# A change to a kernel

A Trainium2 kernel in raw Bass. Each change is traced through the code before it is run; then its result is given, and at the end why.

## The inputs

From the reference program:

~~~python
kernel_name = 'mk_gps_d2_gnn_r32_f13a30'
~~~

The reference program's inputs, by name, type and shape:

~~~text
x: float32 [3125, 256]
src: int32 [50000]
dst: int32 [50000]
edge_weight: float32 [50000]
L0_gnn_weight: float32 [256, 256]
L0_mix_W_qk: float32 [2, 256, 256]
L0_mix_b_qk: float32 [2, 256]
L0_mix_W_v: float32 [256, 256]
L0_mix_b_v: float32 [256]
L0_mix_gamma: float32 [256]
L0_mix_beta: float32 [256]
L0_ffn_router_w: float32 [32, 256]
L0_ffn_router_b: float32 [32]
L0_ffn_W1: float32 [32, 256, 64]
L0_ffn_b1: float32 [32, 64]
L0_ffn_W2: float32 [32, 64, 256]
L0_ffn_b2: float32 [32, 256]
L1_gnn_W_in: float32 [256, 256]
L1_gnn_b_in: float32 [256]
L1_gnn_W_agg: float32 [3, 256, 256]
L1_gnn_W_self: float32 [3, 256, 256]
L1_gnn_b_hid: float32 [3, 256]
L1_gnn_W_out: float32 [256, 256]
L1_gnn_b_out: float32 [256]
L1_mix_W_qkv: float32 [256, 768]
L1_mix_b_qkv: float32 [768]
L1_mix_W_out: float32 [256, 256]
L1_mix_b_out: float32 [256]
L1_ffn_Wr: float32 [256, 8]
L1_ffn_br: float32 [8]
L1_ffn_W1: float32 [8, 256, 512]
L1_ffn_b1: float32 [8, 512]
L1_ffn_W2: float32 [8, 512, 256]
L1_ffn_b2: float32 [8, 256]
L1_ffn_gamma: float32 [256]
L1_ffn_beta: float32 [256]
~~~

## The kernel

This version passes the check below. Parts that the changes do not touch are left out, as marked.

~~~python
from contextlib import ExitStack
import concourse.bass as bass
from concourse import mybir
F32 = mybir.dt.float32
BF16 = mybir.dt.bfloat16
I32 = mybir.dt.int32
U32 = mybir.dt.uint32
ALU = mybir.AluOpType
ACT = mybir.ActivationFunctionType
AX = mybir.AxisListType.X
P = 128
N, D, E = 3125, 256, 50000
KD = D // P
T = -(-N // P)
TAIL = N - (T - 1) * P
NP = T * P
EC = -(-E // P)
EREST = E - (EC - 1) * P
U = 32
NT = -(-((E + T * (P - 1)) // P) // U) * U
RING = 16
MRING = 8
SLOTS = 4
AHEAD = 4
AW = D + 1
EX, H0 = 32, 64
FT = -(-((N + EX * (P - 1)) // P) // 8) * 8
EX1, H1 = 8, 512
J1 = 2 * H1 // P
EPS = 1e-5
CAPACITY = float(-(-N * 5 // (4 * EX1)))
CH = [(c * 512, min(512, N - c * 512)) for c in range(-(-N // 512))]
CHP = [(c * 512, min(512, NP - c * 512)) for c in range(-(-NP // 512))]
TG = [(0, 8), (8, 8), (16, 6), (22, 3)]
def gps_kernel(nc, x, src, dst, edge_weight, gnn0_W, mix0_Wqk, mix0_bqk, mix0_Wv, mix0_bv, mix0_gamma,
# ... lines 36 to 38 left out
    records_d = nc.dram_tensor("records_d", [P, NT, 3], F32).ap()
    rows_d = nc.dram_tensor("rows_d", [NP, D], F32).ap()
    xs_d = nc.dram_tensor("xs_d", [FT * P, D], F32).ap()
    ys_d = nc.dram_tensor("ys_d", [FT * P, D], F32).ap()
    with ExitStack() as ctx:
        def sb(name, shape, dt=F32):
            return ctx.enter_context(nc.sbuf_tensor(name, shape, dt))
        sems = {}
        def sem(name):
            if name not in sems:
                sems[name] = ctx.enter_context(nc.semaphore(name))
            return sems[name]
# ... lines 51 to 55 left out
        accF = sb("accF", [P, (T + 1) * AW])
# ... lines 57 to 82 left out
        banks = [ctx.enter_context(nc.psum_tensor(f"bank{i}", [P, 512], F32)) for i in range(8)]
        def cols(a, n):
            return small[:, a:a + n]
# ... lines 86 to 92 left out
        top = cols(528, 96)
# ... lines 94 to 96 left out
        EP = EC + 1
# ... lines 98 to 101 left out
        EQ = EP // 4
# ... lines 103 to 117 left out
        f_x = accF[:, 0:1024].rearrange("p (s n) -> p s n", s=4)
# ... lines 119 to 121 left out
        f_row, f_exp = accF[0:3 * EX, 2816:2944], top[0:3 * EX, 0:FT]
# ... lines 123 to 127 left out
        f_y = accF[:, 1536:2560].rearrange("p (s n) -> p s n", s=4)
# ... lines 129 to 140 left out
        WT = oh[:, :, :].rearrange("p a b -> p (a b)").rearrange("p (w k n) -> p w k n", w=2, k=KD)
# ... lines 142 to 145 left out
        s_v, s_k2, s_k4, s_q2, s_junk = (gF[:, i * D:(i + 1) * D] for i in range(2, 7))
# ... lines 147 to 153 left out
        def pt(ap):
            return ap.rearrange("(t p) d -> p t d", p=P)
        def kp(ap):
            return ap.rearrange("(k p) n -> p k n", p=P)
        def row(ap):
            return ap.rearrange("(a n) -> a n", a=1)
        def tw(t):
            return P if t < T - 1 else TAIL
        @block.sync
        def _(sp):
# ... lines 164 to 191 left out
            sp.wait_ge(sem("acc_zero"), 1)
            xs_flat = xs_d.rearrange("(p a) d -> p (a d)", p=P)
            q = FT * D // 4
            for i in range(4):
                sp.dma_start(xs_flat[:, i * q:(i + 1) * q], accF[:, 0:q]).then_inc(sem(f"f_stored{i}"), 16)
            sp.wait_ge(sem("expert_table"), 1)
            for i in range(3):
                sp.dma_start(f_b[EX * i:EX * (i + 1), 0:D], ffn0_b2).then_inc(sem("f_biases"), 16)
                sp.dma_start(f_b[EX * i:EX * (i + 1), D:D + H0], ffn0_b1).then_inc(sem("f_biases"), 16)
            sp.wait_ge(sem("tokens_scattered"), 16 * T)
            def load_tile(n, s):
                e = sp.value_load(eidx[32:33, bass.ds(n, 1)], min_val=0, max_val=EX - 1)
                f = sem(f"f_loaded{s % 4}")
                sp.dma_start(f_x[:, s % 4, :], xs_d[bass.ds(n * P, P), :]).then_inc(f, 16)
                sp.dma_start(f_w1[:, s % 4], ffn0_W1[bass.ds(e, 1)].rearrange("a (k p) n -> p (a k) n", p=P)).then_inc(f, 16)
                sp.dma_start(f_w2[:, s, :], ffn0_W2[bass.ds(e, 1)].rearrange("a p n -> (a p) n")).then_inc(f, 16)
            for s in range(4):
                load_tile(s, s)
            with sp.Fori(0, FT // 8 - 1) as it:
                for s in range(4, 12):
                    sp.wait_ge(sem("f_h_done"), it * 8 + (s - 1))
# ... lines 213 to 233 left out
            sp.wait_ge(sem("lin_taken"), 7 * T)
            sp.dma_start(top[:, 64:80].rearrange("p (k e) -> p k e", e=EX1), kp(ffn1_Wr)).then_inc(sem("wr_loaded"), 16)
            sp.dma_start(rowb[0:1, 512:520], row(ffn1_br)).then_inc(sem("wr_loaded"), 16)
            sp.wait_ge(sem("experts_chosen"), 1)
# ... lines 238 to 240 left out
            for k in range(2):
                e = sp.value_load(eidx[0:1, k:k + 1], min_val=0, max_val=EX1 - 1)
                sp.dma_start(W1c[:, k], ffn1_W1[bass.ds(e, 1)].rearrange("a (k p) n -> p (a k) n", p=P)).then_inc(w, 16)
                sp.dma_start(W2c[:, k * J1 // 2:(k + 1) * J1 // 2, :],
                             ffn1_W2[bass.ds(e, 1)].rearrange("a (j p) n -> p (a j) n", p=P)).then_inc(w, 16)
                sp.dma_start(colb[:, k * J1 // 2:(k + 1) * J1 // 2],
                             ffn1_b1[bass.ds(e, 1)].rearrange("a (j p) -> p (a j)", p=P),
                             allow_slow_non_contiguous=True).then_inc(w, 16)
                sp.dma_start(rowb[0:1, k * D:(k + 1) * D], ffn1_b2[bass.ds(e, 1)]).then_inc(w, 16)
            for c in range(9):
                sp.wait_ge(sem("out_ready"), c + 1)
# ... lines 252 to 259 left out
        def _(pool):
            c = sem("consts")
            nc.gpsimd.iota(iota[:, :], pattern=[[1, P]], base=0, channel_multiplier=0,
                           allow_small_or_imprecise_dtypes=True).then_inc(c, 1)
            pool.wait_ge(c, 1)
            nc.gpsimd.iota(iotaT, pattern=[[1, NT]], base=0, channel_multiplier=0,
                           allow_small_or_imprecise_dtypes=True).then_inc(c, 1)
            pool.wait_ge(c, 2)
            nc.gpsimd.iota(rowid[:, :], pattern=[[0, 1]], base=0, channel_multiplier=1,
                           allow_small_or_imprecise_dtypes=True).then_inc(c, 1)
            nc.gpsimd.memset(ones[:, :], 1.0).then_inc(c, 1)
            nc.gpsimd.memset(ident[:, :], 0.0).then_inc(c, 1)
            pool.wait_ge(c, 5)
            nc.gpsimd.affine_select(out=ident[:, :], in_=ident[:, :], compare_op=ALU.not_equal, fill=1.0, base=0,
                                    pattern=[[-1, P]], channel_multiplier=1).then_inc(c, 1)
# ... lines 275 to 278 left out
            def fill(h, j):
                nc.gpsimd.tensor_copy(idx[:, 8 * h:8 * h + 8], addr[:, bass.ds(j, 8)]).then_inc(copied, 1)
                nc.gpsimd.tensor_copy(srt[:, 8 * h:8 * h + 8, :], edge[:, bass.ds(j, 8), :]).then_inc(copied, 1)
            def scatter(u, rows_n, part):
                pool.indirect_dma_start(records_d.rearrange("p t c -> (p t) c"),
                                        bass.IndirectOffsetOnAxis(ap=idx[0:rows_n, u:u + 1], axis=0),
                                        srt[0:rows_n, u, :], None).then_inc(sem(f"sort_part{part}"), 16)
            pool.wait_ge(sem("recs_empty"), 1)
            for q in (1, 2, 3):
                pool.dma_start(records_d[:, NT * (q - 1) // 3:NT * q // 3], recs[:, NT * (q - 1) // 3:NT * q // 3, :])\
                    .then_inc(sem(f"sort_part{q}"), 16)
            for q in (1, 2, 3):
                pool.wait_ge(sem(f"sort_part{q}"), 16)
            pool.wait_ge(sem("edge_slots"), 1)
            fill(0, 0)
            with pool.Fori(0, EC // U) as it:
                for q in range(4):
                    if q == 3:
                        pool.wait_ge(sem("edge_slots"), it + 2)
                    pool.wait_ge(sem(f"sort_part{(q + 1) % 4}"), it * 128 + (128 if q == 3 else 16))
                    fill((q + 1) % 4, it * U + 8 * q + 8)
                    pool.wait_ge(copied, it * 8 + (2 * q + 2))
                    pool.sem_inc(sem("sort_turn"))
                    for u in range(8 * q, 8 * q + 8):
                        scatter(u, P, q)
            pool.wait_ge(copied, 8 * (EC // U) + 2)
            for u in range(EC % U):
                scatter(u, P if u < EC % U - 1 else EREST, 0)
            def gathers(a):
                pool.wait_ge(sem("rows_stored"), 16 * len(TG) * (a + 1))
                with pool.Fori(0, NT // U) as it:
                    for q in range(U // 8):
                        pool.wait_ge(sem("gather_idx"), it * (U // 8) + (a * NT // 8 + q + 1))
                        for u in range(8 * q, 8 * q + 8):
                            if u % 4 == 0:
                                pool.wait_ge(sem("product"), it * U + (a * NT + u + 4 + U - RING))
                                pool.sem_inc(sem("gather_turn"))
                            pool.indirect_dma_start(g[:, u % RING, 0:D], None, rows_d,
                                                    bass.IndirectOffsetOnAxis(ap=idx[:, u:u + 1], axis=0))\
                                .then_inc(sem(f"gathered{u % RING}"), 16)
                pool.wait_ge(sem("product"), U + (a + 1) * NT)
                pool.sem_inc(sem("agg_gathered"))
            gathers(0)
            for s in range(4):
                pool.wait_ge(sem(f"f_stored{s}"), 16)
            pool.wait_ge(sem("pos_ready"), 1)
            for t in range(T):
                pool.indirect_dma_start(xs_d, bass.IndirectOffsetOnAxis(ap=posI[0:tw(t), t:t + 1], axis=0),
                                        rows[0:tw(t), t, :], None).then_inc(sem("tokens_scattered"), 16)
            for s in range(4):
                pool.wait_ge(sem(f"f_stored{s}"), 16 + 16 * FT // 4)
            for t in range(T):
                pool.indirect_dma_start(vals[0:tw(t), t, :], None, ys_d,
                                        bass.IndirectOffsetOnAxis(ap=posI[0:tw(t), t:t + 1], axis=0))\
                    .then_inc(sem("tokens_back"), 16)
            for a in range(1, 4):
                gathers(a)
        @block.scalar
        def _(act):
            step = [0]
            def link(ins):
                step[0] += 1
                ins.then_inc(sem("act_step"), 1)
                act.wait_ge(sem("act_step"), step[0])
            def sqrt_of(k):
                act.wait_ge(sem("var_ready"), k + 1)
                nc.scalar.sqrt(ln[:, 1, :], ln[:, 0, :]).then_inc(sem("sqrt_ready"), 1)
            def take_transposed(s, dest, relu=False, rows_stage=None):
                for t in range(T + 2):
                    if t < T:
                        act.wait_ge(sem("tr_done"), s * T + t + 1)
                        nc.scalar.activation(dest[:, :, t * P:(t + 1) * P],
                                             banks[t % 2][:, 0:2 * P].rearrange("p (k n) -> p k n", k=KD),
                                             ACT.Relu if relu else ACT.Copy).then_inc(sem("tr_taken"), 1)
                    if rows_stage is not None and t >= 2:
                        act.wait_ge(sem("lin_done"), rows_stage * T + t - 1)
                        nc.scalar.copy(rows[:, t - 2, :], banks[4 + t % 2][:, 0:D]).then_inc(sem("lin_taken"), 1)
                        act.wait_ge(sem("lin_taken"), rows_stage * T + t - 1)
                        act.sem_inc(sem("rows_ready"), 1)
            def take_linearT(first, chunks, dest, bias):
                for e in range(KD):
                    for c, (a, n) in enumerate(chunks):
                        i = e * len(chunks) + c
                        act.wait_ge(sem("lt_done"), first + i + 1)
                        nc.scalar.activation(dest[:, e, a:a + n], banks[2 + i % 2][:, 0:n], ACT.Identity,
                                             bias=bias[:, e:e + 1]).then_inc(sem("lt_taken"), 1)
            def indices(a, it, parts):
                for q in parts:
                    act.wait_ge(sem("product"), it * U + (a * NT + 8 * q + 8))
                    nc.scalar.copy(idx[:, 8 * (q % 4):8 * (q % 4) + 8], recs[:, bass.ds(it * U + 8 * q, 8), 0])\
                        .then_inc(sem("gather_idx"), 1)
            def link_loop(ins, name, k, n, i):
                ins.then_inc(sem(name), 1)
                act.wait_ge(sem(name), k * n + (i + 1))
            def mix_first(k):
                act.wait_ge(sem("m_kv_done"), k + 1)
                nc.scalar.copy(s_x, xT[:, :, bass.ds(k * P, P)]).then_inc(sem("m_x"), 1)
                act.wait_ge(sem("m_proj"), k + 1)
                link_loop(nc.scalar.activation(s_junk, banks[2][:, 0:D], ACT.Copy, accum_out=m1[:, 0:1]), "m_link", k, 3, 0)
                link_loop(nc.scalar.mul(m1[:, 1:2], m1[:, 0:1], -1.0 / D), "m_link", k, 3, 1)
                nc.scalar.activation(s_k2, banks[2][:, 0:D], ACT.Square, bias=m1[:, 1:2],
                                     accum_out=m1[:, 2:3]).then_inc(sem("m_square"), 1)
                nc.scalar.copy(s_v, banks[2][:, D:2 * D]).then_inc(sem("m_v"), 1)
                act.wait_ge(sem("m_scale"), k + 1)
                link_loop(nc.scalar.mul(s_k2, s_k2, m1[:, 4:5]), "m_link", k, 3, 2)
                nc.scalar.square(s_k4, s_k2).then_inc(sem("m_k4"), 1)
            def mix_second(k):
                act.wait_ge(sem("n_mixed"), k + 1)
                act.wait_ge(sem("n_scale"), k + 1)
                nc.scalar.copy(s_x, xT[:, :, bass.ds(k * P, P)]).then_inc(sem("n_x"), 1)
                act.wait_ge(sem("n_proj"), k + 1)
                link_loop(nc.scalar.activation(s_junk, banks[2][:, 0:D], ACT.Copy, accum_out=m1[:, 0:1]), "n_alink", k, 3, 0)
# ... lines 391 to 396 left out
                act.wait_ge(sem("n_qT"), k + 1)
                nc.scalar.copy(s_q2T, banks[0][:, 0:D].rearrange("p (k n) -> p k n", k=KD)).then_inc(sem("n_qT_taken"), 1)
            def self_rows(l, k):
                act.wait_ge(sem("self_taken"), k + (l * T + 1))
                nc.scalar.copy(s_h, hT[:, :, bass.ds(k * P, P)]).then_inc(sem("self_x"), 1)
            def beside(l, k):
                if l > 0:
                    self_rows(l, k)
                if l == 0:
                    mix_first(k)
                elif l == 1:
                    mix_second(k)
            def layer(l):
                last = NT // U - 1
                indices(l + 1, 0, (0, 1))
                with act.Fori(0, last) as it:
                    indices(l + 1, it, (2, 3))
                    beside(l, it * 2)
                    indices(l + 1, it, (4, 5))
                    beside(l, it * 2 + 1)
                indices(l + 1, last, (2, 3))
                beside(l, last * 2)
# ... lines 419 to 433 left out
            for k in range(KD):
                act.wait_ge(sem("wqT_done"), k + 1)
                nc.scalar.copy(WqT[:, k, :], banks[k][:, 0:D]).then_inc(sem("wqT_taken"), 1)
            act.wait_ge(sem("mx_done"), KD + 1)
            for k in range(KD):
                nc.scalar.copy(Mx[:, k, :], banks[2 + k][:, 0:D]).then_inc(sem("mx_taken"), 1)
            nc.scalar.copy(rowb[0:1, 256:512], banks[6][0:1, 0:D]).then_inc(sem("mx_taken"), 1)
            act.wait_ge(sem("rwT_done"), 1)
            nc.scalar.copy(rwT, banks[0][:, 0:2 * EX].rearrange("p (k n) -> p k n", k=KD)).then_inc(sem("rwT_taken"), 1)
            act.wait_ge(sem("recs_loaded"), 16)
            with act.Fori(0, NT // U) as it:
# ... lines 445 to 455 left out
            act.dma_start(colb[:, 10:12], mix1_bqkv[2 * D:3 * D].rearrange("(k p) -> p k", p=P), allow_slow_non_contiguous=True).then_inc(w, 16)
            def take_xT(n, b):
                act.wait_ge(sem("f_xt_done"), n + 1)
                act.wait_ge(sem("f_h_done"), n + 1)
                nc.scalar.copy(f_xT[:, b], banks[b][:, 0:2 * P].rearrange("p (k n) -> p k n", k=KD))\
                    .then_inc(sem("f_xt_taken"), 1)
            def take_h(n, b):
                act.wait_ge(sem("f_h_done"), n + 3)
                act.wait_ge(sem("f_o_done"), n + 1)
                nc.scalar.activation(f_h[:, b, :], banks[2 + b][0:H0, 0:P], ACT.Relu).then_inc(sem("f_h_taken"), 1)
            take_xT(0, 0)
            take_xT(1, 1)
            take_h(0, 0)
            def store_tile(n, s):
                act.wait_ge(sem("f_y_ready"), n + 3)
                act.dma_start(ys_d[bass.ds(n * P, P), :], f_y[:, s, :]).then_inc(sem(f"f_stored{s}"), 16)
            with act.Fori(0, FT // 8 - 1) as it:
                for s in range(8):
                    take_xT(it * 8 + (s + 2), s % 2)
                    take_h(it * 8 + (s + 1), (s + 1) % 2)
                    store_tile(it * 8 + s, s % 4)
            for n in range(FT - 8, FT):
                if n + 2 < FT:
                    take_xT(n + 2, n % 2)
                if n + 1 < FT:
                    take_h(n + 1, (n + 1) % 2)
                store_tile(n, n % 4)
            for w in range(2):
                act.wait_ge(sem("WT_done"), w + 1)
                for k in range(KD):
                    nc.scalar.copy(WT[:, w, k, :], banks[k][:, 0:D]).then_inc(sem("WT_taken"), 1)
            act.wait_ge(sem("fold_done"), 4)
            for k in range(KD):
                nc.scalar.copy(Was[:, 0, k, :], banks[2 + k][:, :]).then_inc(sem("fold_taken"), 1)
                nc.scalar.copy(Wvo[:, k, :], banks[4 + k][:, 0:D]).then_inc(sem("fold_taken"), 1)
            nc.scalar.copy(rowb[0:1, 768:1024], banks[7][0:1, 0:D]).then_inc(sem("fold_taken"), 1)
            sqrt_of(2)
            take_transposed(2, xT)
            for l in range(3):
                if l == 1:
# ... lines 496 to 498 left out
                    for k in range(KD):
                        nc.scalar.copy(kvT[:, k, :], banks[k][:, 0:D]).then_inc(sem("kvT_taken"), 1)
                    act.wait_ge(sem("m2_done"), 1)
                    for k in range(KD):
                        nc.scalar.copy(kv[:, k, :], banks[2 + k][:, 0:D]).then_inc(sem("m2_taken"), 1)
                layer(l)
                take_transposed(3 + l, hT, relu=True, rows_stage=4 + l if l < 2 else None)
            sqrt_of(3)
            take_transposed(6, xT)
            act.wait_ge(sem("rt_exp1"), 1)
            nc.scalar.activation(top[0:1, 16:24], top[0:1, 8:16], ACT.Exp).then_inc(sem("rt_exp1d"), 1)
            act.wait_ge(sem("rt_exp2"), 1)
            nc.scalar.activation(top[0:1, 16:24], top[0:1, 8:16], ACT.Exp).then_inc(sem("rt_exp2d"), 1)
            act.wait_ge(sem("rt_exp3"), 1)
            nc.scalar.activation(top[0:1, 50:52], top[0:1, 48:50], ACT.Exp).then_inc(sem("rt_exp3d"), 1)
            act.wait_ge(sem("w_ffn1"), 160)
            i = 0
            for c in range(9):
# ... lines 517 to 525 left out
        def _(dve):
            step = [0]
            V = nc.vector
            def link(ins):
                step[0] += 1
                ins.then_inc(sem("dve_step"), 1)
                dve.wait_ge(sem("dve_step"), step[0])
            def layer_norm(k, source, dest, ready, after=None):
# ... lines 534 to 543 left out
                for t in range(T + 4):
                    if t < T:
                        V.tensor_scalar(dest[:, t, :], source[:, t, :], mv[:, t, 0:1], ln[:, 2, t:t + 1],
                                        ALU.subtract, ALU.mult).then_inc(sem(ready), 1)
                    if after and t >= 4:
                        after(t - 4)
            def newton(r, v, tmp):
                link(V.tensor_tensor(tmp, r, r, ALU.mult))
                link(V.tensor_tensor(tmp, tmp, v, ALU.mult))
                link(V.tensor_scalar(tmp, tmp, -0.5, 1.5, ALU.mult, ALU.add))
                link(V.tensor_tensor(r, r, tmp, ALU.mult))
# ... lines 555 to 576 left out
            def slots_of(nb, pre, total, k):
                dve.wait_ge(sem("bin_counts"), k + 1)
                link(V.tensor_scalar(cntI[:, 0:nb], total, float(P - 1), None, ALU.add))
                link(V.tensor_scalar(cntI[:, 0:nb], cntI[:, 0:nb], 7, None, ALU.logical_shift_right))
                link(V.tensor_copy(cnt[:, 0:nb], cntI[:, 0:nb]))
                link(V.tensor_tensor_scan(endt[:, 0:nb], ones[:, 0:nb], cnt[:, 0:nb], 0.0, ALU.mult, ALU.add))
                link(V.tensor_tensor(off[:, 0:nb], endt[:, 0:nb], cnt[:, 0:nb], ALU.subtract))
                link(V.tensor_scalar(off[:, 0:nb], off[:, 0:nb], float(P), -1.0, ALU.mult, ALU.add))
                link(V.tensor_tensor(off[:, 0:nb], off[:, 0:nb], pre, ALU.add))
# ... lines 586 to 608 left out
            layer_norm(0, x_sb, rows, "normed")
            V.memset(accF[:, :], 0.0).then_inc(sem("acc_zero"), 1)
            dve.wait_ge(sem("w_block0"), 11 * 16)
            for t in range(T):
# ... lines 613 to 645 left out
            def row_matrices(a, slot, tiles, done):
                m = oh[:, slot:slot + AHEAD, :]
                ins = V.tensor_tensor(m, iota[:, :].unsqueeze(1).to_broadcast([P, AHEAD, P]),
                                      recs[:, tiles, 1].unsqueeze(2).to_broadcast([P, AHEAD, P]), ALU.is_equal)
                if a == 0:
                    ins.then_inc(sem("matrix_01"), 1)
                    dve.wait_ge(sem("matrix_01"), done)
                    ins = V.tensor_tensor(m, m, recs[:, tiles, 2].unsqueeze(2).to_broadcast([P, AHEAD, P]), ALU.mult)
                ins.then_inc(sem("row_matrix"), 1)
            def sum_products(a, it, u):
                if u % AHEAD == 0:
                    row_matrices(a, (u + AHEAD) % MRING, bass.ds(it * U + (u + AHEAD), AHEAD),
                                 it * (U // AHEAD) + (u // AHEAD + 2))
                tile = dve.value_load(bins[:, bass.ds(it * U + u, 1)]).with_bounds(min_val=0, max_val=T)
                if u % 2 == 0:
                    dve.wait_ge(sem("product"), it * U + (a * NT + u + 2 + U))
                dve.wait_ge(sem("summed"), it * U + (a * NT + u + SLOTS))
                to = acc[:, bass.ds(tile, 1), :].rearrange("p a b -> p (a b)")
                V.tensor_tensor(to, to, banks[4 + u % SLOTS][:, 0:AW], ALU.add).then_inc(sem("summed"), 1)
            def start_sums(a):
                dve.wait_ge(sem("rows_stored"), 16 * len(TG) * (a + 1))
                V.memset(g[:, :, D:AW], 1.0).then_inc(sem("g_ones"), 1)
                row_matrices(a, 0, slice(0, AHEAD), 1)
            def take_self(k):
                dve.wait_ge(sem("self_done"), k[1])
                V.tensor_tensor(vals[:, bass.ds(k[0], 1), :].rearrange("p a b -> p (a b)"), banks[3][:, D:2 * D],
                                bcast[:, :], ALU.add).then_inc(sem("self_taken"), 1)
# ... lines 673 to 697 left out
            def link_loop(ins, name, k, n, i):
                ins.then_inc(sem(name), 1)
                dve.wait_ge(sem(name), k * n + (i + 1))
            def layer_sums(l):
                start_sums(l + 1)
                last = NT // U - 1
                with dve.Fori(0, last) as it:
                    for u in range(U):
                        beside(l, it * 2 + u // 16, u % 16)
                        sum_products(l + 1, it, u)
                for u in range(U):
                    if u < 16:
                        beside(l, last * 2, u)
                    sum_products(l + 1, last, u)
                dve.wait_ge(sem("summed"), (l + 2) * NT + SLOTS)
            dve.wait_ge(sem("recs_loaded"), 16)
            for s in range(4):
                dve.wait_ge(sem(f"f_stored{s}"), 16)
            start_sums(0)
            with dve.Fori(0, NT // U) as it:
                for u in range(U):
                    sum_products(0, it, u)
# ... lines 720 to 722 left out
            def take_logits(t):
                dve.wait_ge(sem("lin_done"), 2 * T + t + 1)
                V.tensor_copy(r_lg[:, t, :], banks[4 + t % 2][:, 0:EX]).then_inc(sem("lin_taken"), 1)
# ... lines 726 to 752 left out
            link(V.tensor_scalar(f_exp, f_exp, float(EX - 1), None, ALU.min))
            V.tensor_copy(eidx[32:33, 0:FT], f_exp[32:33, :]).then_inc(sem("expert_table"), 1)
            link(V.tensor_scalar(f_row, ones[0:3 * EX, :], rowid[0:3 * EX, :], None, ALU.mult))
            for i in (1, 2):
# ... lines 757 to 760 left out
            for i in (1, 2):
                for j in range(i, 3):
                    s = slice(EX * j, EX * (j + 1))
                    link(V.tensor_tensor(f_rest[s, :], (f_b if i == 1 else f_rest)[s, :], f_parts[s, :], ALU.subtract))
                    link(V.tensor_copy(f_parts[s, :], f_rest[s, :]))
            dve.sem_inc(sem("f_parts"), 1)
            def select(s, e):
                V.tensor_scalar(f_sel[:, s, :], f_row, e, None, ALU.is_equal).then_inc(sem("f_selected"), 1)
            def take_y(n, s, stored):
                dve.wait_ge(sem("f_o_done"), n + 3)
                dve.wait_ge(sem(f"f_stored{s}"), stored)
                V.tensor_scalar(f_y[:, s, :], banks[4 + s % 2][:, 0:D], 0.0, None, ALU.max)\
                    .then_inc(sem("f_y_ready"), 1)
            for s in range(4):
                select(s, f_exp[:, s:s + 1])
            dve.sem_inc(sem("f_y_ready"), 2)
            with dve.Fori(0, FT // 8 - 1) as it:
                for s in range(8):
                    take_y(it * 8 + s, s % 4, it * 32 + (16 + 16 * (s // 4)))
                    select(s % 4, f_exp[:, bass.ds(it * 8 + (s + 4), 1)])
            for n in range(FT - 8, FT):
                take_y(n, n % 4, 16 + 16 * (n // 4))
                if n + 4 < FT:
                    select(n % 4, f_exp[:, n + 4:n + 5])
            dve.wait_ge(sem("w_gnn1"), 10 * 16)
            for k in range(KD):
# ... lines 787 to 796 left out
            def rows_out(t):
                dve.wait_ge(sem("lin_done"), 3 * T + t + 1)
                V.tensor_tensor(rows[:, t, :], banks[4 + t % 2][:, 0:D], gbias, ALU.add).then_inc(sem("lin_taken"), 1)
                dve.wait_ge(sem("lin_taken"), 3 * T + t + 1)
                dve.sem_inc(sem("rows_ready"), 1)
# ... lines 802 to 844 left out
            dve.wait_ge(sem("wr_loaded"), 32)
            link(V.tensor_tensor(lg, banks[7][0:1, 0:EX1], rowb[0:1, 512:520], ALU.add))
            def softmax8(k):
                link(V.tensor_reduce(s1, lg, AX, ALU.max))
                V.tensor_scalar(e8, lg, s1, None, ALU.subtract).then_inc(sem(f"rt_exp{k}"), 1)
                dve.wait_ge(sem(f"rt_exp{k}d"), 1)
                link(V.tensor_reduce(s1, p8, AX, ALU.add))
                link(V.reciprocal(s2, s1))
                link(V.tensor_scalar(p8, p8, s2, None, ALU.mult))
            softmax8(1)
# ... lines 855 to 861 left out
            softmax8(2)
            link(V.max(out=v8, in_=p8))
            link(V.max_index(out=eidx[0:1, 8:16].bitcast(U32), in_max=v8, in_values=p8))
            link(V.tensor_copy(top[0:1, 56:64], eidx[0:1, 8:16].bitcast(U32)))
            V.tensor_copy(eidx[0:1, 0:8], top[0:1, 56:64]).then_inc(sem("experts_chosen"), 1)
            V.tensor_scalar(top[0:1, 48:50], v8[:, 0:2], v8[:, 0:1], None, ALU.subtract).then_inc(sem("rt_exp3"), 1)
            dve.wait_ge(sem("rt_exp3d"), 1)
            link(V.tensor_reduce(s1, top[0:1, 50:52], AX, ALU.add))
            link(V.reciprocal(s2, s1))
            V.tensor_scalar(top[0:1, 52:54], top[0:1, 50:52], s2, None, ALU.mult).then_inc(sem("gates_ready"), 1)
            dve.wait_ge(sem("gates_spread"), 1)
            link(V.tensor_copy(kinv, banks[7][:, 16:18]))
# ... lines 874 to 910 left out
        def _(pe):
            mm, tr = nc.tensor.matmul, nc.tensor.transpose
            def transpose(s, t):
                pe.wait_ge(sem("normed"), s * T + t + 1)
                if s * T + t >= 2:
                    pe.wait_ge(sem("tr_taken"), s * T + t - 1)
                for k in range(KD):
                    last = tr(banks[t % 2][:, k * P:(k + 1) * P], rows[:, t, k * P:(k + 1) * P], ident[:, :])
                last.then_inc(sem("tr_done"), 1)
            def transposes(s):
                for t in range(T):
                    transpose(s, t)
            def transposes_and_linear(s, s2, source, W, n, bias=None):
                for t in range(T + 2):
                    if t < T:
                        transpose(s, t)
                    if t >= 2:
                        pe.wait_ge(sem("tr_taken"), s * T + t - 1)
                        linear_tile(s2, t - 2, source, W, n, bias)
            def linear_tile(s, t, source, W, n, bias=None):
                pe.wait_ge(sem("lin_taken"), s * T + max(t - 1, 0)) if s or t >= 2 else None
                o = banks[4 + t % 2][:, 0:n]
                if bias is not None:
                    mm(o, ones[0:1, :], bias, start=True, stop=False)
                for k in range(KD):
                    last = mm(o, source[:, k, t * P:(t + 1) * P], W[:, k, 0:n],
                              start=k == 0 and bias is None, stop=k == KD - 1)
                last.then_inc(sem("lin_done"), 1)
            def linear(s, source, W, n, bias=None):
                for t in range(T):
                    linear_tile(s, t, source, W, n, bias)
            def linearT(first, chunks, W):
                for e in range(KD):
                    for c, (a, n) in enumerate(chunks):
                        i = e * len(chunks) + c
                        if first + i >= 2:
                            pe.wait_ge(sem("lt_taken"), first + i - 1)
                        for k in range(KD):
                            last = mm(banks[2 + i % 2][:, 0:n], W[:, k, e * P:(e + 1) * P], xT[:, k, a:a + n],
                                      start=k == 0, stop=k == KD - 1)
                        last.then_inc(sem("lt_done"), 1)
            def bin_counts(nb, k):
                pe.wait_ge(sem("edge_rowtot"), k + 1)
                mm(banks[7][:, 0:nb], tri[:, :], rowtot[:, 0:nb], start=True, stop=True)
                mm(banks[7][:, 32:32 + nb], ones[:, :], rowtot[:, 0:nb], start=True, stop=True)\
                    .then_inc(sem("bin_counts"), 1)
# ... lines 957 to 1000 left out
            def product(a, it, u):
                pe.wait_ge(sem(f"gathered{u % RING}"), it * (16 * U // RING) + (16 * (a * NT // RING + u // RING + 1)))
                if u % AHEAD == 0:
                    pe.wait_ge(sem("row_matrix"), it * (U // AHEAD) + (a * (NT // AHEAD + 1) + u // AHEAD + 1))
                pe.wait_ge(sem("summed"), it * U + (a * NT + u + 1))
                mm(banks[4 + u % SLOTS][:, 0:AW], oh[:, u % MRING, :], g[:, u % RING, :],
                   start=True, stop=True).then_inc(sem("product"), 1)
# ... lines 1008 to 1016 left out
            bin_counts(EX, 1)
            pe.sem_inc(sem("f_h_done"), 2)
            pe.sem_inc(sem("f_o_done"), 2)
            pe.wait_ge(sem("lin_taken"), 3 * T)
            def f_transpose(s, loaded):
                pe.wait_ge(sem(f"f_loaded{s}"), loaded)
                for k in range(KD):
                    last = tr(banks[s % 2][:, k * P:(k + 1) * P], f_x[:, s, k * P:(k + 1) * P], ident[:, :])
                last.then_inc(sem("f_xt_done"), 1)
            def f_hidden(n, s):
                pe.wait_ge(sem("f_xt_taken"), n + 1)
                pe.wait_ge(sem("f_selected"), n + 1)
                o = banks[2 + s % 2][0:H0, 0:P]
                mm(o, f_b1, f_sel[:, s % 4, :], start=True, stop=False)
                for k in range(KD):
                    last = mm(o, f_w1[:, s % 4, k, :], f_xT[:, s % 2, k, :], start=False, stop=k == KD - 1)
                last.then_inc(sem("f_h_done"), 1)
            def f_out(n, s):
                pe.wait_ge(sem("f_h_taken"), n + 1)
                pe.wait_ge(sem("f_y_ready"), n + 1)
                o = banks[4 + s % 2][:, 0:D]
                mm(o, f_sel[:, s % 4, :], f_b2, start=True, stop=False)
                mm(o, f_h[:, s % 2, :], f_w2[:, s, :], start=False, stop=True).then_inc(sem("f_o_done"), 1)
            pe.wait_ge(sem("f_parts"), 1)
            f_transpose(0, 48)
            f_transpose(1, 48)
            f_hidden(0, 0)
            with pe.Fori(0, FT // 8 - 1) as it:
                for s in range(8):
                    f_transpose((s + 2) % 4, it * 96 + 48 * ((s + 2) // 4 + 1))
                    f_hidden(it * 8 + (s + 1), (s + 1) % 8)
                    f_out(it * 8 + s, s)
            for n in range(FT - 8, FT):
                if n + 2 < FT:
                    f_transpose((n + 2) % 4, 48 * ((n + 2) // 4 + 1))
                if n + 1 < FT:
                    f_hidden(n + 1, (n + 1) % 8)
                f_out(n, n % 8)
            pe.wait_ge(sem("w_gnn1"), 10 * 16)
            for w, W in enumerate((Wio[:, 0], Wqkv[:, :, 2 * D:3 * D])):
# ... lines 1057 to 1061 left out
                        last = tr(banks[k][:, j * P:(j + 1) * P], W[:, j, k * P:(k + 1) * P], ident[:, :])
                last.then_inc(sem("WT_done"), 1)
            pe.wait_ge(sem("WT_taken"), 2 * KD)
            for w, (W, n) in enumerate(((Was[:, 0], 2 * D), (Wo1, D))):
                for j in range(KD):
                    for k in range(KD):
                        last = mm(banks[2 + 2 * w + j][:, 0:n], WT[:, w, k, j * P:(j + 1) * P], W[:, k, 0:n],
# ... lines 1069 to 1126 left out
            def layer_products(l):
                pe.wait_ge(sem("g_ones"), l + 2)
                last = NT // U - 1
                with pe.Fori(0, last) as it:
                    for u in range(U):
                        beside(l, it * 2 + u // 16, u % 16, P)
                        product(l + 1, it, u)
                for u in range(U):
                    if u < 16:
                        beside(l, last * 2, u, TAIL)
                    product(l + 1, last, u)
# ... lines 1138 to 1177 left out
            pe.wait_ge(sem("gates_ready"), 1)
            mm(banks[7][:, 16:18], ones[0:1, :], top[0:1, 52:54], start=True, stop=True).then_inc(sem("gates_spread"), 1)
            pe.wait_ge(sem("w_ffn1"), 160)
            pe.wait_ge(sem("lin_taken"), 7 * T)
# ... lines 1182 to 1203 left out
_INS = ['x', 'src', 'dst', 'edge_weight', 'L0_gnn_weight', 'L0_mix_W_qk', 'L0_mix_b_qk', 'L0_mix_W_v', 'L0_mix_b_v',
# ... lines 1205 to 1208 left out
def kernel(**inputs):
# ... lines 1210 to 1215 left out
    for name in _INS:
        a = _np.ascontiguousarray(inputs[name])
        arrays[f"in_{name}"] = a
        args.append(nc.dram_tensor(f"in_{name}", a.shape, _mybir.dt.from_np(a.dtype), kind="ExternalInput").ap())
    args.append(nc.dram_tensor("out_0", (N, D), F32, kind="ExternalOutput").ap())
# ... lines 1221 to 1224 left out
~~~

## The check

Each version is built for the chip and then run in the instruction-level simulator with its race detector on. The run must end, and the outputs must be finite and agree with the reference within bounds. A version can fail by a data race, a semaphore race, a deadlock, NaN or inf, wrong values, a read of memory that it has not written, or a refusal by the build. The simulator fills memory that was never written with NaN and refuses most reads of bytes that still belong to an earlier tile. The race detector takes semaphore waits and drains, with what follows from them, as order. Queue order serves between TensorE's matmuls and transposes, except in the row-tile case below; on another engine it does not order a compute instruction's write after an earlier compute instruction's read, whatever the distance. It also counts as data races, when nothing orders them, two engines on one PSUM bank and 32-partition quadrant, reads included; two matmuls from different row tiles of one tiling mode into one bank and quadrant; and two Pool instructions in which different Q7 cores both read or both write the same 16 partitions, the cores being counted from each operand's start partition. A wait on an engine's compute instruction covers its earlier compute instructions. Most reads of SBUF or PSUM bytes last written under another tensor's name are refused, padding included.

## Change 1, to the kernel above

~~~diff
--- before.py
+++ after.py
@@ -193,16 +193,14 @@
             xs_flat = xs_d.rearrange("(p a) d -> p (a d)", p=P)
             q = FT * D // 4
             for i in range(4):
-                sp.dma_start(xs_flat[:, i * q:(i + 1) * q], accF[:, 0:q]).then_inc(sem(f"f_stored{i}"), 16)
+                sp.dma_start(xs_flat[:, i * q:(i + 1) * q], accF[:, 0:q]).then_inc(sem("zeros_stored"), 16)
             sp.wait_ge(sem("expert_table"), 1)
             for i in range(3):
                 sp.dma_start(f_b[EX * i:EX * (i + 1), 0:D], ffn0_b2).then_inc(sem("f_biases"), 16)
                 sp.dma_start(f_b[EX * i:EX * (i + 1), D:D + H0], ffn0_b1).then_inc(sem("f_biases"), 16)
-            sp.wait_ge(sem("tokens_scattered"), 16 * T)
             def load_tile(n, s):
                 e = sp.value_load(eidx[32:33, bass.ds(n, 1)], min_val=0, max_val=EX - 1)
                 f = sem(f"f_loaded{s % 4}")
-                sp.dma_start(f_x[:, s % 4, :], xs_d[bass.ds(n * P, P), :]).then_inc(f, 16)
                 sp.dma_start(f_w1[:, s % 4], ffn0_W1[bass.ds(e, 1)].rearrange("a (k p) n -> p (a k) n", p=P)).then_inc(f, 16)
                 sp.dma_start(f_w2[:, s, :], ffn0_W2[bass.ds(e, 1)].rearrange("a p n -> (a p) n")).then_inc(f, 16)
             for s in range(4):
@@ -298,7 +296,7 @@
                     pool.wait_ge(sem(f"sort_part{(q + 1) % 4}"), it * 128 + (128 if q == 3 else 16))
                     fill((q + 1) % 4, it * U + 8 * q + 8)
                     pool.wait_ge(copied, it * 8 + (2 * q + 2))
-                    pool.sem_inc(sem("sort_turn"))
+                    pool.sem_inc(sem("turn"))
                     for u in range(8 * q, 8 * q + 8):
                         scatter(u, P, q)
             pool.wait_ge(copied, 8 * (EC // U) + 2)
@@ -312,21 +310,25 @@
                         for u in range(8 * q, 8 * q + 8):
                             if u % 4 == 0:
                                 pool.wait_ge(sem("product"), it * U + (a * NT + u + 4 + U - RING))
-                                pool.sem_inc(sem("gather_turn"))
+                                pool.sem_inc(sem("turn"))
                             pool.indirect_dma_start(g[:, u % RING, 0:D], None, rows_d,
                                                     bass.IndirectOffsetOnAxis(ap=idx[:, u:u + 1], axis=0))\
                                 .then_inc(sem(f"gathered{u % RING}"), 16)
                 pool.wait_ge(sem("product"), U + (a + 1) * NT)
                 pool.sem_inc(sem("agg_gathered"))
             gathers(0)
-            for s in range(4):
-                pool.wait_ge(sem(f"f_stored{s}"), 16)
+            pool.wait_ge(sem("zeros_stored"), 64)
             pool.wait_ge(sem("pos_ready"), 1)
             for t in range(T):
                 pool.indirect_dma_start(xs_d, bass.IndirectOffsetOnAxis(ap=posI[0:tw(t), t:t + 1], axis=0),
                                         rows[0:tw(t), t, :], None).then_inc(sem("tokens_scattered"), 16)
+            with pool.Fori(0, FT // 4) as it:
+                for s in range(4):
+                    pool.wait_ge(sem("f_y_ready"), it * 4 + (s + 3))
+                    pool.sem_inc(sem("turn"))
+                    pool.dma_start(ys_d[bass.ds((it * 4 + s) * P, P), :], f_y[:, s, :]).then_inc(sem(f"f_stored{s}"), 16)
             for s in range(4):
-                pool.wait_ge(sem(f"f_stored{s}"), 16 + 16 * FT // 4)
+                pool.wait_ge(sem(f"f_stored{s}"), 16 * FT // 4)
             for t in range(T):
                 pool.indirect_dma_start(vals[0:tw(t), t, :], None, ys_d,
                                         bass.IndirectOffsetOnAxis(ap=posI[0:tw(t), t:t + 1], axis=0))\
@@ -378,7 +380,7 @@
                 link_loop(nc.scalar.mul(m1[:, 1:2], m1[:, 0:1], -1.0 / D), "m_link", k, 3, 1)
                 nc.scalar.activation(s_k2, banks[2][:, 0:D], ACT.Square, bias=m1[:, 1:2],
                                      accum_out=m1[:, 2:3]).then_inc(sem("m_square"), 1)
-                nc.scalar.copy(s_v, banks[2][:, D:2 * D]).then_inc(sem("m_v"), 1)
+                nc.scalar.copy(s_v, banks[2][:, D:2 * D])
                 act.wait_ge(sem("m_scale"), k + 1)
                 link_loop(nc.scalar.mul(s_k2, s_k2, m1[:, 4:5]), "m_link", k, 3, 2)
                 nc.scalar.square(s_k4, s_k2).then_inc(sem("m_k4"), 1)
@@ -463,23 +465,27 @@
                 act.wait_ge(sem("f_h_done"), n + 3)
                 act.wait_ge(sem("f_o_done"), n + 1)
                 nc.scalar.activation(f_h[:, b, :], banks[2 + b][0:H0, 0:P], ACT.Relu).then_inc(sem("f_h_taken"), 1)
-            take_xT(0, 0)
-            take_xT(1, 1)
+            def load_x(n, s):
+                act.dma_start(f_x[:, s, :], xs_d[bass.ds(n * P, P), :]).then_inc(sem(f"f_x_loaded{s}"), 16)
+            act.wait_ge(sem("tokens_scattered"), 16 * T)
+            for s in range(4):
+                load_x(s, s)
+            for s in range(2):
+                take_xT(s, s)
+                load_x(s + 4, s)
             take_h(0, 0)
-            def store_tile(n, s):
-                act.wait_ge(sem("f_y_ready"), n + 3)
-                act.dma_start(ys_d[bass.ds(n * P, P), :], f_y[:, s, :]).then_inc(sem(f"f_stored{s}"), 16)
             with act.Fori(0, FT // 8 - 1) as it:
                 for s in range(8):
                     take_xT(it * 8 + (s + 2), s % 2)
+                    load_x(it * 8 + (s + 6), (s + 2) % 4)
                     take_h(it * 8 + (s + 1), (s + 1) % 2)
-                    store_tile(it * 8 + s, s % 4)
             for n in range(FT - 8, FT):
                 if n + 2 < FT:
                     take_xT(n + 2, n % 2)
+                if n + 6 < FT:
+                    load_x(n + 6, (n + 2) % 4)
                 if n + 1 < FT:
                     take_h(n + 1, (n + 1) % 2)
-                store_tile(n, n % 4)
             for w in range(2):
                 act.wait_ge(sem("WT_done"), w + 1)
                 for k in range(KD):
@@ -505,12 +511,12 @@
                 take_transposed(3 + l, hT, relu=True, rows_stage=4 + l if l < 2 else None)
             sqrt_of(3)
             take_transposed(6, xT)
-            act.wait_ge(sem("rt_exp1"), 1)
-            nc.scalar.activation(top[0:1, 16:24], top[0:1, 8:16], ACT.Exp).then_inc(sem("rt_exp1d"), 1)
-            act.wait_ge(sem("rt_exp2"), 1)
-            nc.scalar.activation(top[0:1, 16:24], top[0:1, 8:16], ACT.Exp).then_inc(sem("rt_exp2d"), 1)
-            act.wait_ge(sem("rt_exp3"), 1)
-            nc.scalar.activation(top[0:1, 50:52], top[0:1, 48:50], ACT.Exp).then_inc(sem("rt_exp3d"), 1)
+            act.wait_ge(sem("rt_exp"), 1)
+            nc.scalar.activation(top[0:1, 16:24], top[0:1, 8:16], ACT.Exp).then_inc(sem("rt_exp_done"), 1)
+            act.wait_ge(sem("rt_exp"), 2)
+            nc.scalar.activation(top[0:1, 16:24], top[0:1, 8:16], ACT.Exp).then_inc(sem("rt_exp_done"), 1)
+            act.wait_ge(sem("rt_exp"), 3)
+            nc.scalar.activation(top[0:1, 50:52], top[0:1, 48:50], ACT.Exp).then_inc(sem("rt_exp_done"), 1)
             act.wait_ge(sem("w_ffn1"), 160)
             i = 0
             for c in range(9):
@@ -711,8 +717,7 @@
                     sum_products(l + 1, last, u)
                 dve.wait_ge(sem("summed"), (l + 2) * NT + SLOTS)
             dve.wait_ge(sem("recs_loaded"), 16)
-            for s in range(4):
-                dve.wait_ge(sem(f"f_stored{s}"), 16)
+            dve.wait_ge(sem("zeros_stored"), 64)
             start_sums(0)
             with dve.Fori(0, NT // U) as it:
                 for u in range(U):
@@ -768,18 +773,22 @@
                 V.tensor_scalar(f_sel[:, s, :], f_row, e, None, ALU.is_equal).then_inc(sem("f_selected"), 1)
             def take_y(n, s, stored):
                 dve.wait_ge(sem("f_o_done"), n + 3)
-                dve.wait_ge(sem(f"f_stored{s}"), stored)
+                if stored is not None:
+                    dve.wait_ge(sem(f"f_stored{s}"), stored)
                 V.tensor_scalar(f_y[:, s, :], banks[4 + s % 2][:, 0:D], 0.0, None, ALU.max)\
                     .then_inc(sem("f_y_ready"), 1)
             for s in range(4):
                 select(s, f_exp[:, s:s + 1])
             dve.sem_inc(sem("f_y_ready"), 2)
-            with dve.Fori(0, FT // 8 - 1) as it:
-                for s in range(8):
-                    take_y(it * 8 + s, s % 4, it * 32 + (16 + 16 * (s // 4)))
-                    select(s % 4, f_exp[:, bass.ds(it * 8 + (s + 4), 1)])
-            for n in range(FT - 8, FT):
-                take_y(n, n % 4, 16 + 16 * (n // 4))
+            for n in range(4):
+                take_y(n, n, None)
+                select(n, f_exp[:, n + 4:n + 5])
+            with dve.Fori(0, FT // 4 - 2) as it:
+                for s in range(4):
+                    take_y(it * 4 + (s + 4), s, it * 16 + 16)
+                    select(s, f_exp[:, bass.ds(it * 4 + (s + 8), 1)])
+            for n in range(FT - 4, FT):
+                take_y(n, n % 4, 16 * (n // 4))
                 if n + 4 < FT:
                     select(n % 4, f_exp[:, n + 4:n + 5])
             dve.wait_ge(sem("w_gnn1"), 10 * 16)
@@ -846,8 +855,8 @@
             link(V.tensor_tensor(lg, banks[7][0:1, 0:EX1], rowb[0:1, 512:520], ALU.add))
             def softmax8(k):
                 link(V.tensor_reduce(s1, lg, AX, ALU.max))
-                V.tensor_scalar(e8, lg, s1, None, ALU.subtract).then_inc(sem(f"rt_exp{k}"), 1)
-                dve.wait_ge(sem(f"rt_exp{k}d"), 1)
+                V.tensor_scalar(e8, lg, s1, None, ALU.subtract).then_inc(sem("rt_exp"), 1)
+                dve.wait_ge(sem("rt_exp_done"), k)
                 link(V.tensor_reduce(s1, p8, AX, ALU.add))
                 link(V.reciprocal(s2, s1))
                 link(V.tensor_scalar(p8, p8, s2, None, ALU.mult))
@@ -864,8 +873,8 @@
             link(V.max_index(out=eidx[0:1, 8:16].bitcast(U32), in_max=v8, in_values=p8))
             link(V.tensor_copy(top[0:1, 56:64], eidx[0:1, 8:16].bitcast(U32)))
             V.tensor_copy(eidx[0:1, 0:8], top[0:1, 56:64]).then_inc(sem("experts_chosen"), 1)
-            V.tensor_scalar(top[0:1, 48:50], v8[:, 0:2], v8[:, 0:1], None, ALU.subtract).then_inc(sem("rt_exp3"), 1)
-            dve.wait_ge(sem("rt_exp3d"), 1)
+            V.tensor_scalar(top[0:1, 48:50], v8[:, 0:2], v8[:, 0:1], None, ALU.subtract).then_inc(sem("rt_exp"), 1)
+            dve.wait_ge(sem("rt_exp_done"), 3)
             link(V.tensor_reduce(s1, top[0:1, 50:52], AX, ALU.add))
             link(V.reciprocal(s2, s1))
             V.tensor_scalar(top[0:1, 52:54], top[0:1, 50:52], s2, None, ALU.mult).then_inc(sem("gates_ready"), 1)
@@ -1019,11 +1028,12 @@
             pe.sem_inc(sem("f_o_done"), 2)
             pe.wait_ge(sem("lin_taken"), 3 * T)
             def f_transpose(s, loaded):
-                pe.wait_ge(sem(f"f_loaded{s}"), loaded)
+                pe.wait_ge(sem(f"f_x_loaded{s}"), loaded)
                 for k in range(KD):
                     last = tr(banks[s % 2][:, k * P:(k + 1) * P], f_x[:, s, k * P:(k + 1) * P], ident[:, :])
                 last.then_inc(sem("f_xt_done"), 1)
-            def f_hidden(n, s):
+            def f_hidden(n, s, loaded):
+                pe.wait_ge(sem(f"f_loaded{s % 4}"), loaded)
                 pe.wait_ge(sem("f_xt_taken"), n + 1)
                 pe.wait_ge(sem("f_selected"), n + 1)
                 o = banks[2 + s % 2][0:H0, 0:P]
@@ -1038,19 +1048,19 @@
                 mm(o, f_sel[:, s % 4, :], f_b2, start=True, stop=False)
                 mm(o, f_h[:, s % 2, :], f_w2[:, s, :], start=False, stop=True).then_inc(sem("f_o_done"), 1)
             pe.wait_ge(sem("f_parts"), 1)
-            f_transpose(0, 48)
-            f_transpose(1, 48)
-            f_hidden(0, 0)
+            f_transpose(0, 16)
+            f_transpose(1, 16)
+            f_hidden(0, 0, 32)
             with pe.Fori(0, FT // 8 - 1) as it:
                 for s in range(8):
-                    f_transpose((s + 2) % 4, it * 96 + 48 * ((s + 2) // 4 + 1))
-                    f_hidden(it * 8 + (s + 1), (s + 1) % 8)
+                    f_transpose((s + 2) % 4, it * 32 + 16 * ((s + 2) // 4 + 1))
+                    f_hidden(it * 8 + (s + 1), (s + 1) % 8, it * 64 + 32 * ((s + 1) // 4 + 1))
                     f_out(it * 8 + s, s)
             for n in range(FT - 8, FT):
                 if n + 2 < FT:
-                    f_transpose((n + 2) % 4, 48 * ((n + 2) // 4 + 1))
+                    f_transpose((n + 2) % 4, 16 * ((n + 2) // 4 + 1))
                 if n + 1 < FT:
-                    f_hidden(n + 1, (n + 1) % 8)
+                    f_hidden(n + 1, (n + 1) % 8, 32 * ((n + 1) // 4 + 1))
                 f_out(n, n % 8)
             pe.wait_ge(sem("w_gnn1"), 10 * 16)
             for w, W in enumerate((Wio[:, 0], Wqkv[:, :, 2 * D:3 * D])):
@@ -1062,6 +1072,7 @@
                         last = tr(banks[k][:, j * P:(j + 1) * P], W[:, j, k * P:(k + 1) * P], ident[:, :])
                 last.then_inc(sem("WT_done"), 1)
             pe.wait_ge(sem("WT_taken"), 2 * KD)
+            pe.wait_ge(sem("f_y_ready"), FT + 2)
             for w, (W, n) in enumerate(((Was[:, 0], 2 * D), (Wo1, D))):
                 for j in range(KD):
                     for k in range(KD):
~~~

### Trace

Step 1. Hunks in order.
- SP: the four zero stores of `xs_flat` signal `zeros_stored`. The `tokens_scattered` wait and the `f_x` load leave SP.
- Pool: `sort_turn` and `gather_turn` become `turn`. The wait is now `zeros_stored` 64. A new `Fori(0, FT // 4)` stores `f_y` to `ys_d`, and the final `f_stored` target loses 16.
- Act: `m_v` increment dropped. `load_x` added with `f_x_loaded{s}`, `store_tile` removed, and `rt_exp1..3` merged into `rt_exp` and `rt_exp_done`.
- DVE: `zeros_stored` wait, `take_y` loop reshaped, exp semaphores merged.
- PE: `f_transpose` waits `f_x_loaded`, `f_hidden` waits `f_loaded`, and there is a new wait `f_y_ready >= FT + 2`.

Step 2. Constants. (3125 + 32*127)//128 = 56, so FT = 56. T = 25, NT = 416, q = 56*256/4 = 3584 columns, and `accF` has 26*257 = 6682.

Step 3. Zero stores. Four DMAs on one semaphore could confuse a partial wait. Both readers wait for 64, which is the total of 4*16, so only full completion passes. DVE waits 64 before `start_sums(0)` and its later adds into `acc`. Pool waits 64 before scattering into `xs_d`. Both overlaps are closed.

Step 4. `turn`. Pool alone increments it: 48 times in the sort, 104 per gather pass (416 over four) and 56 in the new loop, 520 in all. No printed line waits on it or on the old names. Semaphore names: removed are two turns, `m_v` and six exp names (9); added are `turn`, `zeros_stored`, `rt_exp`, `rt_exp_done` and four `f_x_loaded` (8). The count does not grow.

Step 5. `f_x` loads on Act. Prologue: tiles 0..3 into slots 0..3, then after `take_xT(0)` and `take_xT(1)` tiles 4 and 5 into slots 0 and 1. Loop it=0, s=0: `take_xT(2)`, then `load_x(6, 2)`. it=5, s=7: `take_xT(49)`, `load_x(53, 1)`. Tail: n=48 loads 54 into slot 2, n=49 loads 55 into slot 3. Every tile 0..55 is loaded once, in slot n % 4.
Can a load overwrite a slot that PE still reads? `take_xT(n)` waits `f_xt_done` n+1, which is the last transpose of tile n, and the load of n+4 follows that wait on the same sequencer. Closed.

Step 6. `f_x_loaded` values. The transpose of tile 8it+s+2 waits it*32 + 16*((s+2)//4+1). it=0, s=0: 16. s=7: 9//4=2, so 48, the third load of slot 1 (tiles 1, 5, 9). it=5, s=7: 160+48 = 208, tile 49, 49//4+1 = 13, 13*16 = 208. Tail tile 55: 14*16 = 224. Only one load per slot is in flight, because load n+4 needs transpose n, which waited for load n. No mixed increments.

Step 7. `f_loaded` now rises 32 per tile. `f_hidden(0, 0, 32)`. Loop it=0, s=7: tile 8, slot 0, 32*(8//4+1) = 96. it=5, s=7: 320+96 = 416, tile 48, 13*32 = 416. Tail tile 55: 448 = 14*32. Both the W1 and W2 DMAs are counted, so the `f_w2` read in `f_out` is also covered. SP's loop wait `f_h_done >= it*8+(s-1)` with base 2 means hidden(n-4) done for load n, which frees the W1 slot; `f_out(n-8)` precedes that on PE, freeing an eight-slot W2. The transposes no longer read anything SP loads.

Step 8. The `tokens_scattered` wait also held back the first weight loads. Could these now land on live bytes? SP still waits `expert_table`, a DVE increment covering earlier DVE work. No printed DVE line after `expert_table` raises `pos_ready`, so that lies in the unprinted lines before it. The scatter still in flight reads `rows` and `posI` and writes `xs_d`. The location of `f_w1` and `f_w2` is left out.

Step 9. The reverse: the `f_x` load no longer waits `expert_table`, only `tokens_scattered`, whose chain goes through `pos_ready`. DVE work between `pos_ready` and `expert_table` could in principle use `accF[:, 0:1024]`. The printed part there works on `f_exp` in `top`; the rest is left out. This stays a residual doubt, not a finding. `f_row` is at columns 2816..2943, outside `f_x`.

Step 10. Pool stores. Store n waits `f_y_ready` n+3; the base is 2 from `sem_inc` and `take_y(n)` makes it n+3. Loop it=0..13 covers 0..55. Each `f_stored{s}` ends at 14*16 = 224, and the final wait is 16*56//4 = 224. Source SBUF and destination DRAM suit a Pool DMA, with no cast. VectorE in a 2-port mode can delay its descriptors, per the Trainium skill's SBUF page, but only for an instruction's length. Whether a loop-register offset is legal on the Pool queue is not stated by the Trainium skill; `dma_start` takes the same form on SP and Act here.

Step 11. `take_y`. n=0..3 have no slot wait: is anything still reading or writing `f_y` there? The `f_o_done` n+3 wait comes from PE, which waited `f_parts` and `f_selected`, so earlier DVE work is covered, and the zero stores were waited for at 64. n=4..51: it=0 gives 16, it=11 gives 192 = 16*(51//4). Tail 52..55: 16*13 = 208. Each equals the count of the preceding store in that slot. `select` calls: 4 + 4 + 48 = 56, and each overwrites `f_sel` after `f_out(n)`.

Step 12. Cycles. Act waits for the scatter, and Pool scatters before its store loop. PE transposes 0 and 1 need loads that Act issued before any take. `take_xT(1)` needs `f_h_done` 2, which is the base. Act's `take_xT(2)` needs `f_h_done` 3, from hidden(0), which needs only `f_xt_taken` 1, `f_selected` 1 and SP's loads. `f_out(n)` needs `f_y_ready` n+1, that is `take_y(n-2)`; that needs store n-6, on Pool, which needs `take_y(n-6)`. No circle. The last trips have the same shape.

Step 13. Waits lost with `store_tile`. Act's `f_y_ready` waits formerly stood before `WT_taken`, so PE's fold into banks 2..5 followed DVE's reads of banks 4 and 5. PE now waits FT + 2 = 58 = 2 + 56 itself, directly before those matmuls. The WT transposes before it use banks 0 and 1, whose last readers PE had waited for through `f_xt_taken`. Act's copies into `WT` (`oh`) follow `WT_done`, after PE's last FFN reads. Banks 2 and 3 were read by `take_h`, covered by `f_h_taken`.

Step 14. Exp semaphores. DVE raises `rt_exp` to 2 only after `rt_exp_done` 1, and to 3 only after 2. Act waits 1, 2, 3 in order. Each value has one meaning, so the sharing is safe.

Step 15. `m_v`. `s_v` now has no signal of its own, but the later `square(s_k4, ...)` signals `m_k4`, and a wait on that covers the copy. No wait on `m_v` is printed or altered; `beside` is partly left out.

Step 16. Later reuse of `accF`. The `f_y` stores are reading it; Pool waits all four `f_stored` at 224 before `tokens_back`, so the end of the stores is still carried on through that chain.

Step 17. Weighing. All counts agree and each removed wait has a replacement. The riskiest access is PE's fold write to banks 4 and 5 against DVE's last `take_y`, closed by `pe.wait_ge(sem("f_y_ready"), FT + 2)`. The leftover doubt is aliasing in unprinted lines (steps 8 and 9), which would be a data race. The forecast is a pass.

Verdict before the run: it passes the check (chance of passing: 82 in 100).

### Result

The version passed the check.

## Why change 1 passed

A near version failed with a data race:

~~~text
PsumBankConflict: PSUM bank conflict (core 0): PE WRITE(bank4) and the earlier DVE READ(bank4) both use PSUM bank 4, partitions 0-31, and nothing orders them: the earlier instruction is DVE instruction #1201 and engine PE is only synchronized with DVE instructions through #1200.
Prior Instruction I-4667 : DVE TensorScalarPtr wait:S[f_stored2]>=208 out=[dt.float32@accF_set+2048:[[6682, 128], [1, 256]]] in=[dt.float32@bank4_set:[[512, 128], [1, 256]], 0] op0=AluOpType.max reverse0=False op1=AluOpType.bypass reverse1=False apply_transpose=False is_tensor_scalar_addr=False is_scalar_tensor_tensor=False is_tensor_tensor_scan=False negate_second_output=False  update:S[f_y_ready]++1
[cut]
~~~

From that version to this one:

~~~diff
--- before.py
+++ after.py
@@ -1073,4 +1073,5 @@
                 last.then_inc(sem("WT_done"), 1)
             pe.wait_ge(sem("WT_taken"), 2 * KD)
+            pe.wait_ge(sem("f_y_ready"), FT + 2)
             for w, (W, n) in enumerate(((Was[:, 0], 2 * D), (Wo1, D))):
                 for j in range(KD):
~~~

The weakest place is the end of the expert layer. DVE's `take_y` reads `banks[4 + s % 2]`, and PE's fold matmuls later write `banks[2 + 2 * w + j]`, banks 2 to 5.

In the kernel before the change, Act ran `store_tile(55, 3)`, which waited `f_y_ready` 58, before its `WT` copies. PE's `WT_taken` wait therefore carried DVE's last reads. The change moves the stores to Pool, so `WT_taken` no longer does.

What remains is `f_out(55)`, which waits `f_y_ready` 56. That value comes from `take_y(53)`: base 2 plus 54 calls.

The near version's message agrees. DVE #1201 waits `f_stored2` 208 = 16 * (54 // 4), writes `accF` at 2048 = 1536 + 2 * 256 and reads bank 4, so it is `take_y(54)`. PE is synchronized only through #1200. `take_y(55)` on bank 5 was equally open by the code; no run shows it.

The added `pe.wait_ge(sem("f_y_ready"), FT + 2)` asks for 58 = 2 + 56, reached only after `take_y(55)`. The rule is in the message and in the Trainium skill's PSUM page: two engines on one bank and quadrant must be ordered, and on trn2 such an overlap raises an error and can corrupt data.

The trace in hindsight. The forecast was right. Step 13 decided it: it found the order lost with `store_tile` and closed it with the 58 wait, which the near version's run confirms. Step 11 has one slip: of the 56 `select` calls it says "each overwrites `f_sel` after `f_out(n)`", but the first four precede every `f_out`; 52 overwrite. The other numbers recount correctly. Steps 8 and 9 rested on left-out lines, and step 8's placing of `pos_ready` before `expert_table` was a guess. The pass settles, for the simulator, the aliasing doubts of steps 8 and 9 and the build's acceptance of the Pool store in step 10.

To carry over. When stores or other consumers move from one engine to another, list what else the old engine's waits carried, especially the last trips' PSUM reads before the banks are reused, and check that the next writer still waits for the final count.
